# A change to a kernel

A Trainium2 kernel in Tile. Each change is traced through the code before it is run; then its result is given, and at the end why.

## The inputs

The reference program's inputs, by name, type and shape:

~~~text
L0_attn_x: float32 [4, 512, 1024]
L0_ffn_W_base: float32 [1024, 1024]
L0_ffn_b_base: float32 [1024]
L0_ffn_W_gate: float32 [8, 1024]
L0_ffn_A: float32 [8, 16, 1024]
L0_ffn_B: float32 [8, 1024, 16]
L1_attn_wq_a: float32 [256, 1024]
L1_attn_q_a_ln_w: float32 [256]
L1_attn_wq_b: float32 [4096, 256]
L1_attn_wkv_a: float32 [128, 1024]
L1_attn_kv_a_ln_w: float32 [64]
L1_attn_wkv_b: float32 [6144, 64]
L1_attn_wo: float32 [1024, 4096]
L1_ffn_W: float32 [1024, 1024]
L1_ffn_b: float32 [1024]
L1_ffn_A: float32 [8, 16, 1024]
L1_ffn_B: float32 [8, 1024, 16]
L1_ffn_router_W: float32 [8, 1024]
L1_ffn_router_b: float32 [8]
~~~

## The kernel

This version passes the check below. Parts that the changes do not touch are left out, as marked.

~~~python
import math
from contextlib import ExitStack
import concourse.bass as bass
import concourse.tile as tile
from concourse import mybir
from concourse.masks import make_causal_mask, make_identity
from concourse._compat import with_exitstack
F32 = mybir.dt.float32
FR = mybir.dt.float32r
AF = mybir.ActivationFunctionType
ALU = mybir.AluOpType
AX = mybir.AxisListType
PSUM = bass.MemoryType.PSUM
DRAM = bass.MemoryType.DRAM
P = 128
NB, S, D = 4, 512, 1024
NT = NB * S // P
TPB = S // P
ND = D // P
E, R = 8, 16
ER = E * R
H, NOPE, ROPE, VD, KVR, QR = 32, 64, 64, 128, 64, 256
HG = 8
NG = H // HG
HQ = 4
# ... lines 26 to 33 left out
W1B = (ER + D) // 4
KINDS = ("b11", "t1", "t2", "b22", "t3", "b21", "t4")
@with_exitstack
def block_kernel(ctx: ExitStack, tc: tile.TileContext, a: dict, out: bass.AP):
    nc = tc.nc
    V, A, G, T = nc.vector, nc.scalar, nc.gpsimd, nc.tensor
    const = ctx.enter_context(tc.tile_pool(name="const", bufs=1))
    small = ctx.enter_context(tc.tile_pool(name="small", bufs=3))
    dram = ctx.enter_context(tc.tile_pool(name="scratch", bufs=1, space=DRAM))
# ... lines 43 to 53 left out
    epsilons = {}
    for eps in (1e-5, 1e-6):
        epsilons[eps] = const.tile([P, 1], F32, name=f"eps{len(epsilons)}")
# ... lines 57 to 68 left out
    def f32(t):
        return t.bitcast(F32)
    def rsqrt(v, n, eps, name="y2", bufs=3):
        root = small.tile([P, n], F32, name="root")
        A.activation(root, v, AF.Sqrt, bias=epsilons[eps])
        y = small.tile([P, n], F32, name="y")
        V.reciprocal(y, root)
        t = small.tile([P, n], F32, name="nt")
        V.scalar_tensor_tensor(out=t, in0=y, scalar=-0.5, in1=y, op0=ALU.mult, op1=ALU.mult)
        V.scalar_tensor_tensor(out=t, in0=v, scalar=eps, in1=t, op0=ALU.add, op1=ALU.mult)
        y2 = small.tile([P, n], F32, name=name, bufs=bufs)
        V.scalar_tensor_tensor(out=y2, in0=t, scalar=1.5, in1=y, op0=ALU.add, op1=ALU.mult)
        return y2
    def statistics(xs, tag="", bufs=3, junk=()):
        n = len(xs)
        mv = small.tile([P, n, 2], F32, name=f"mv{tag}", bufs=bufs)
        for k, xt in enumerate(xs):
            if k < len(junk):
                nm = small.tile([P, 1], F32, name="nm")
                A.activation(junk[k], xt, AF.Identity, scale=-1.0 / D, accum_out=nm)
                sq = small.tile([P, 1], F32, name="sq")
                A.activation(junk[k], xt, AF.Square, bias=nm, accum_out=sq)
                V.tensor_scalar(mv[:, k, 0:1], nm, -1.0, None, ALU.mult)
                V.tensor_scalar(mv[:, k, 1:2], sq, 1.0 / D, None, ALU.mult)
                continue
            st = small.tile([P, 2, 6], F32, name="st")
            for c in range(2):
                V.bn_stats(st[:, c, :], xt[:, c * 512 : (c + 1) * 512])
            V.bn_aggr(mv[:, k, :], st)
        return mv, rsqrt(mv[:, :, 1], n, 1e-5, f"rstd{tag}", bufs)
    def normalise(dst, xt, mv, rstd, k):
        return V.tensor_scalar(dst, xt, mv[:, k, 0:1], rstd[:, k : k + 1], ALU.subtract, ALU.mult)
# ... lines 101 to 103 left out
    def matmul3(ps, ah, al, bh, bl, start, stop, **kw):
        T.matmul(ps, lhsT=al, rhs=bh, start=start, stop=False, **kw)
        T.matmul(ps, lhsT=ah, rhs=bl, start=False, stop=False, **kw)
        T.matmul(ps, lhsT=ah, rhs=bh, start=False, stop=stop, **kw)
    def transposed(h, pools, ptp, sums=None):
# ... lines 109 to 111 left out
        for half in range(2):
# ... lines 113 to 116 left out
            part = slice(half * 4, half * 4 + 4)
# ... lines 118 to 126 left out
    def load_split(pool, stage, src, shape, name, eng=None):
# ... lines 128 to 134 left out
    GA, GB = 20, 12
    NQA, NQ = GA // 4, NGR // 4
    wpools, aside = ExitStack(), ExitStack()
    with tc.tile_pool(name="a_hTB", bufs=1) as hTBp, tc.tile_pool(name="a_WB", bufs=GB // 4) as WBp, \
            tc.tile_pool(name="a_work", bufs=2) as wk:
# ... lines 140 to 176 left out
        def mix(q, w, j, psp):
            ps = psp.tile([P, 4, P], F32, name="ps")
# ... lines 179 to 181 left out
            xs = xv[:, j, 4 * q : 4 * q + 4]
            V.tensor_tensor(xs, xs, ps.rearrange("p g (n l) -> p g n l", n=NB), ALU.add)
        psA, psB = ExitStack(), ExitStack()
        with tc.tile_pool(name="a_hB", bufs=1) as hBp, tc.tile_pool(name="a_hA", bufs=2) as hAp:
# ... lines 186 to 189 left out
            with tc.tile_pool(name="a_pt", bufs=NQ - NQA, space=PSUM, side="right") as ptp:
                for j in range(TPB):
                    hA = hAp.tile([P, GA, P], F32, name="hA")
                    xs = [x[:, n * TPB + j, :] for n in range(NB)]
                    mv, rstd = statistics(xs, junk=[junk] * (1 + j % 2))
# ... lines 195 to 199 left out
                    for q in range(NQ):
                        pt = ptp.tile([P, 4, P], F32, name="pt")
                        for g in range(4 * q, 4 * q + 4):
                            src = hA[:, g, :] if g < GA else hB[j][:, g - GA, :]
# ... lines 204 to 206 left out
                    for g in range(GA):
                        T.matmul(gA[g // 4][:, g % 4, :], lhsT=hA[:, g, :], rhs=hA[:, g, :],
                                 start=(j == 0 and g % 4 == 0), stop=(j == TPB - 1),
                                 skip_group_check=True)
# ... lines 211 to 228 left out
        with tc.tile_pool(name="a_ps", bufs=4, space=PSUM) as psp:
# ... lines 230 to 248 left out
    def base(hts, w, cols, pop, part):
        hh, hl = hts
        po = []
        for c0, c1 in cols[part]:
            ps = pop.tile([P, 512], F32, name="po")
            for ch in range(ND):
                wh, wl = w[ch]
# ... lines 256 to 259 left out
    def weigh(po, rw, ptp, wk):
        hw = wk.tile([P, E, R], F32, name="hw")
# ... lines 262 to 266 left out
        hwl = wk.tile([P, P], FR, name="hwl")
        split_psum(hwh, hwl, pt[:, 0, :])
        return hwh, hwl
    def finish(xt, po, hw, cols, bt, to=None):
        at = 0
        first = cols[-1][1] - D
        for s, (c0, c1) in enumerate(cols):
            skip = first if s == 0 else 0
            n = c1 - c0 - skip
            matmul3(po[s][:, skip : c1 - c0], hw[0], hw[1], bt[0][:, at : at + n],
                    bt[1][:, at : at + n], start=False, stop=True, skip_group_check=True)
            done = V.tensor_tensor(xt[:, at : at + n], xt[:, at : at + n],
                                   po[s][:, skip : c1 - c0], ALU.add)
            if to is not None:
                nc.sync.dma_start(out=to[:, at : at + n], in_=xt[:, at : at + n])
            at += n
        return done
    LAST = slice(2, 3)
    order = [n * TPB + j for j in range(TPB) for n in range(NB)]
    x_d = [[dram.tile([P, 512], F32, name=f"x_d{t}_{k}") for k in range(2)] for t in range(NT)]
    rawp = ctx.enter_context(tc.tile_pool(name="raw", bufs=1))
    NA = QR + KVR + ROPE
    wA = []
    def split_shared(pool, ch):
        r = rawA[:, ch * NA : (ch + 1) * NA]
        h, l = (pool.tile([P, NA], FR, name=f"wA{ch}{k}") for k in "hl")
# ... lines 293 to 299 stand in the diff
        for k in range(2):
            nc.sync.dma_start(out=room[:, 2 * k * W1B : 2 * (k + 1) * W1B],
                              in_=a["w1"][c + k * ND // 2][:, 2 * s * W1B : 2 * (s + 1) * W1B])
# ... lines 303 to 312 stand in the diff
            nc.sync.dma_start(
                out=w1_d[kind, s][:, :, c, :],
# ... lines 315 to 320 stand in the diff
    stats1, hts1, c1 = {}, {}, ExitStack()
    order1 = order[:1] + [1, 2] + [t for t in order[1:] if t not in (1, 2, 3)]
    order1.insert(6, 3)
    def turn1(s, ptp):
        h = hp1.tile([P, D], F32, name="h")
        n, j = divmod(order1[s], TPB)
        normalise(h, x[:, order1[s], :], *stats1[j], n)
        return transposed(h, (hTh1, hTl1), ptp)
    with tc.tile_pool(name="b_h", bufs=2) as hp, tc.tile_pool(name="b_hTh", bufs=2) as hTh, \
            tc.tile_pool(name="b_hTl", bufs=2) as hTl, tc.tile_pool(name="b_w", bufs=1) as bwp, \
            tc.tile_pool(name="b_work", bufs=2) as wk, \
            tc.tile_pool(name="b_pt", bufs=2, space=PSUM) as ptp, \
            tc.tile_pool(name="b_po", bufs=6, space=PSUM) as pop:
        with tc.tile_pool(name="b_stB", bufs=1) as stage:
            b0h, b0l = load_split(bwp, stage, a["b0T"], [P, D], "b0", G)
        bias0 = broadcast_rows(bwp, a["b0"], D, "bias0")
        def route(lg):
            def best(values):
                m = small.tile([P, 1], F32, name="best")
                V.tensor_reduce(m, values, AX.X, ALU.max)
                eq = wk.tile([P, E], F32, name="eq")
                V.scalar_tensor_tensor(out=eq, in0=values, scalar=m, in1=rank,
                                       op0=ALU.is_equal, op1=ALU.mult)
                k = small.tile([P, 1], F32, name="key")
                V.tensor_reduce(k, eq, AX.X, ALU.max)
                one = wk.tile([P, E], F32, name="one")
# ... lines 347 to 350 left out
            V.scalar_tensor_tensor(out=rest, in0=one1, scalar=NEG, in1=lg, op0=ALU.mult, op1=ALU.add)
            m2, one2 = best(rest)
            e2 = small.tile([P, 1], F32, name="e2")
            V.tensor_tensor(e2, m2, m1, ALU.subtract)
            A.activation(e2, e2, AF.Exp)
            w1 = small.tile([P, 1], F32, name="w1")
            V.tensor_scalar(w1, e2, 1.0, None, ALU.add)
            V.reciprocal(w1, w1)
            w2 = small.tile([P, 1], F32, name="w2")
            V.tensor_tensor(w2, e2, w1, ALU.mult)
            rw = wk.tile([P, E], F32, name="rw")
            V.tensor_scalar(rw, one1, w1, None, ALU.mult)
            V.scalar_tensor_tensor(out=rw, in0=one2, scalar=w2, in1=rw, op0=ALU.mult, op1=ALU.add)
            return rw
        def routed(po):
            lg = wk.tile([P, E], F32, name="lg")
            V.tensor_copy(lg, po[0][:, ER : ER + E])
            return route(lg)
        def turn0(s):
            t = order[s]
            h = hp.tile([P, D], F32, name="h")
            with tc.high_priority() if s < 2 else ExitStack():
                normed.append(normalise(h, x[:, t, :], *stats0[s // NB], s % NB))
            return transposed(h, (hTh, hTl), ptp)
        normed = []
# ... lines 376 to 388 stand in the diff
                po[s + 1] = base(hts[s + 1], w0, W0_COLS, pop, slice(0, 1))
            q, k = divmod(s, NB)
            hw = weigh(po[s], routed(po[s]), ptp, wk) if s + 1 < NT else hw_last
            if s + 1 < NT:
                po[s + 1] += base(hts[s + 1], w0, W0_COLS, pop, slice(1, 2))
            if k == 1 and q + 1 < TPB:
                with tc.issue_after(normed[1].ins):
                    stats0[q + 1] = statistics([x[:, n * TPB + q + 1, :] for n in range(NB)])
            if s + 2 < NT:
                hts[s + 2] = turn0(s + 2)
            if s == NT - 1:
                hts1[1] = turn1(1, ptp)
            G.tensor_tensor(x[:, t, :], x[:, t, :], bias0, ALU.add)
            if s == NT - 2:
                hw_last = weigh(po[s + 1], routed(po[s + 1]), ptp, wk)
            if s + 1 < NT:
                po[s + 1] += base(hts[s + 1], w0, W0_COLS, pop, LAST)
            if s == NT - 2:
# ... lines 407 to 410 left out
                hts1[0] = turn1(0, ptp)
            done = finish(x[:, t, :], po.pop(s), hw, W0_COLS, (b0h, b0l))
# ... lines 413 to 428 left out
    slots = [ctx.enter_context(tc.tile_pool(name="slots", bufs=1))] * 2
    attn = ExitStack()
    cc = attn.enter_context(tc.tile_pool(name="c_const", bufs=1))
    wqp = attn.enter_context(tc.tile_pool(name="c_wq", bufs=2))
    inp = attn.enter_context(tc.tile_pool(name="c_in", bufs=2))
    qp = attn.enter_context(tc.tile_pool(name="c_q", bufs=2))
# ... lines 435 to 439 left out
    def fetch_query(qd):
        hs = slice(qd * HQ, (qd + 1) * HQ)
# ... lines 442 to 457 left out
    def prepare_query(fetched, psp, name="po"):
        pe, wqn, wk_ = fetched
        wh = wqp.tile([P, 2, HQ, P], FR, name="wqh")
        wl = wqp.tile([P, 2, HQ, P], FR, name="wql")
        A.copy(wh[:, :, :, NOPE:P], pe)
        G.tensor_tensor(wl[:, :, :, NOPE:P], pe, f32(wh[:, :, :, NOPE:P]), ALU.subtract)
        ps = psp.tile([P, 2, HQ, KVR], F32, name=name)
# ... lines 465 to 471 left out
        return slots[k].tile([P, ND * W1B], F32, name="slot" + "ABC"[k])
# ... lines 473 to 486 left out
    queries, probs, pTs, contexts, wouts = {}, {}, {}, {}, {}
    lo_, hi_, mid = slice(NOPE, NOPE + 32), slice(NOPE + 32, P), slice(NOPE, P)
    def query(u, psp, name):
        g, b, i = units[u]
        wh, wl = wqs[2 * g + i // HQ]
        q = batches[g, b][0]
        ps = psp.tile([P, S], F32, name=name)
# ... lines 494 to 497 left out
    def rotate_query(u):
        ps = queries[u]
        f = qp.tile([P, S], F32, name="qf")
        A.copy(f, ps)
        t2 = qp.tile([P, S], F32, name="t2", bufs=1)
# ... lines 503 to 515 left out
    with tc.tile_pool(name="c1_w", bufs=1, side="right") as wap, \
            tc.tile_pool(name="c1_work", bufs=2) as wk, \
            tc.tile_pool(name="c1_pt", bufs=2, space=PSUM) as ptp, \
# ... lines 519 to 530 left out
        def project(s, hts):
            hh, hl = hts
            pq = pqp.tile([P, NA], F32, name="pq")
            for ch in range(ND):
                matmul3(pq, hh[:, ch, :], hl[:, ch, :], wA[ch][0], wA[ch][1],
                        start=(ch == 0), stop=(ch == ND - 1))
            j = order1[s] % TPB
            ss = small.tile([P, 2], F32, name="ss")
            junk = wk.tile([P, QR], F32, name="junk")
            A.activation(junk, pq[:, 0:QR], AF.Square, scale=QR ** -0.5, accum_out=ss[:, 0:1])
            A.activation(junk[:, 0:KVR], pq[:, QR : QR + KVR], AF.Square, scale=KVR ** -0.5,
                         accum_out=ss[:, 1:2])
            rs = rsqrt(ss, 2, 1e-6)
            qn = wk.tile([P, QR], F32, name="qn")
            kf = wk.tile([P, P], F32, name="kf")
            A.mul(qn, pq[:, 0:QR], rs[:, 0:1])
            V.scalar_tensor_tensor(out=kf[:, 0:KVR], in0=pq[:, QR : QR + KVR],
                                   scalar=rs[:, 1:2], in1=kvlnw, op0=ALU.mult, op1=ALU.mult)
            pe = QR + KVR
            half = ROPE // 2
            t1 = wk.tile([P, ROPE], F32, name="kt1")
            V.tensor_tensor(t1, pq[:, pe : pe + ROPE], ropeN[:, 0, j, :], ALU.mult)
            t2 = wk.tile([P, ROPE], F32, name="kt2")
            V.tensor_tensor(t2[:, 0:half], pq[:, pe + half : pe + ROPE],
                            ropeN[:, 1, j, 0:half], ALU.mult)
            V.tensor_tensor(t2[:, half:ROPE], pq[:, pe : pe + half],
                            ropeN[:, 1, j, half:ROPE], ALU.mult)
            V.tensor_tensor(kf[:, KVR:P], t1, t2, ALU.add)
            return qn, kf
        def keep(s, qk):
            qn, kf = qk
            b, j = divmod(order1[s], TPB)
            at = slice(j * P, (j + 1) * P)
# ... lines 564 to 604 left out
    slots.append(ctx.enter_context(tc.tile_pool(name="slotC", bufs=1, side="right")))
    with ExitStack() as c2:
        wup = c2.enter_context(tc.tile_pool(name="c2_wout", bufs=1, side="right"))
        cxp = c2.enter_context(tc.tile_pool(name="c2_cx", bufs=2, side="right"))
        xsp = c2.enter_context(tc.tile_pool(name="c2_x", bufs=5, side="right"))
        pso = c2.enter_context(tc.tile_pool(name="c2_pso", bufs=1, space=PSUM, side="right"))
# ... lines 611 to 619 left out
        OF = {3: 0, 2: 512, 1: 896, 0: 1152}
# ... lines 621 to 625 left out
        def divisors(u, rs2):
# ... lines 627 to 631 left out
            for k in range(P // 32):
                at = slice(k * 32, (k + 1) * 32)
# ... lines 634 to 640 left out
        def scores(u):
            g, b, i_ = units[u]
            f, h, l = queries.pop(u)
            _, kT, kF, _ = batches[g, b]
# ... lines 645 to 650 left out
            for i in range(TPB - 1, -1, -1):
# ... lines 652 to 655 left out
                else:
                    at = slice((i - 1) * P, i * P)
                    matmul3(ps[:, 0:n], h[:, at], l[:, at], kT[:, 0, 0:n], kT[:, 1, 0:n],
                            start=True, stop=True)
                to = p[:, OF[i] : OF[i] + n]
# ... lines 661 to 684 left out
        def context(u):
            g, b, i = units[u]
            k = batches[g, b][3]
            if i == 0:
                contexts[g, b] = cxp.tile([P, HG // 2, S], F32, name="cx")
# ... lines 690 to 699 left out
        def project(g, b, behind):
            cx, w = contexts.pop((g, b)), wouts[g]
            def add(name, a0, a1, op):
                t = cxp.tile([P, HG // 4, P], F32, name=name, bufs=1)
                V.tensor_tensor(t, a0, a1, op)
                return t
            def split(src):
                h = cxp.tile([P, HG // 4, P], FR, name="cxh", bufs=3)
                l = cxp.tile([P, HG // 4, P], FR, name="cxl", bufs=3)
                A.copy(h, src)
                G.tensor_tensor(l, src, f32(h), ALU.subtract)
                return h, l
            for j in range(0, TPB, 2):
                a11, a12, a21, a22 = (cx[:, k : k + HG // 4, t * P : (t + 1) * P]
                                      for t in (j, j + 1) for k in (0, HG // 4))
                at, xs = {}, {}
                for t, k in ((0, 0), (1, 1), (0, 1), (1, 0)):
                    at[t, k] = x_d[b * TPB + j + t][k]
                    xs[t, k] = xsp.tile([P, 512], F32, name="xs")
                    nc.sync.dma_start(out=xs[t, k], in_=at[t, k])
                s1 = add("s1", a21, a22, ALU.add)
                parts = [split(a11), split(s1)]
                s2 = add("s2", s1, a11, ALU.subtract)
                s4 = add("s4", a12, s2, ALU.subtract)
                s3 = add("s1", a11, a21, ALU.subtract)
                later = [s2, s4, s3, a12, a22]
                banks = {}
                for kind, bank, start, to, last in (
                        ("b11", 0, True, (0, 0), False), ("t1", 1, True, (1, 1), False),
                        ("t2", 0, False, (0, 1), False), ("b22", 1, False, (0, 1), True),
                        ("t3", 0, False, (1, 1), True), ("b21", 1, True, (0, 0), True),
                        ("t4", 0, False, (1, 0), True)):
                    bank = "ab"[(bank + j // 2) % 2]
                    advance(behind)
                    if start:
                        banks[bank] = pso.tile([P, 512], F32, name=f"po{bank}")
                    h, l = parts.pop(0)
                    if later:
                        parts.append(split(later.pop(0)))
                    for c, (wh, wl) in enumerate(w[kind]):
                        matmul3(banks[bank], h[:, c, :], l[:, c, :], wh, wl,
                                start=start and c == 0, stop=c == HG // 4 - 1,
# ... lines 742 to 749 stand in the diff
                        nc.sync.dma_start(out=at[to], in_=xs[to])
                    yield
        def fetch_output(g, pr):
            room = slot(2)
            wo = [room[:, k * D : (k + 1) * D] for k in range(2)]
            for k in range(2):
                nc.sync.dma_start(out=wo[k], in_=a["woT"][g * HG + 2 * pr + k])
            wv = room[:, 2 * D : 2 * D + 2 * KVR].rearrange("p (k d) -> p k d", k=2)
            nc.sync.dma_start(out=wv, in_=a["wv"][:, g * HG + 2 * pr : g * HG + 2 * pr + 2, :])
            return wo, wv
        def prepare_output(g, fetched):
            wouts[g] = {}
            room = raw()[:, 0 : 6 * 512].rearrange("p (k n) -> p k n", k=6)
            prs = [c + k for c in range(HG // 4) for k in (0, HG // 4)]
            def block(n, half, to):
                nonlocal fetched
                wo, wv = fetched
                po = pso.tile([P, 512], F32, name="po" + "ab"[half])
                for k in range(2):
                    T.matmul(po[k * KVR : (k + 1) * KVR, :], lhsT=wv[:, k, :],
                             rhs=wo[k][:, half * 512 : half * 512 + 512], start=True, stop=True)
                A.copy(room[:, to, :], po)
                if half and n + 1 < len(prs):
                    fetched = fetch_output(g, prs[n + 1])
            def keep(kind, at, less=None):
                src = room[:, at, :]
                if less is not None:
                    a0, a1 = less
# ... lines 778 to 783 left out
            def steps():
# ... lines 785 to 806 left out
                yield
                keep("b11", 5)
                yield
                keep("t1", 5, (0, 5))
                yield
                keep("b22", 3)
                yield
                keep("t2", 4, (3, 5))
                yield
                keep("t3", 0, (3, 0))
                yield
                keep("b21", 1)
                yield
                keep("t4", 1, (1, 4))
                yield
            return steps()
        def advance(gen, n=1):
            for _ in range(n):
                if gen is not None:
                    next(gen, None)
        w1, xo, w1p = {}, {}, []
        def load_w1(kind, s, k=None):
            shape = [P, 2, ND // 2, W1B]
            if k is None:
                w = w1p[s].tile(shape, FR, name=f"w{kind}{s}")
# ... lines 832 to 845 stand in the diff
                    nc.sync.dma_start(out=tiles[t][:, k * 512 : (k + 1) * 512], in_=x_d[2 * q + t][k])
        filler = None
        cx = behind = None
        for u in range(NU + 3):
            B, i = divmod(u - 3, HG)
            g, b = divmod(B, NB)
            if i == 0 and B > 0:
                filler = project(*divmod(B - 1, NB), behind)
            per = ((4, 1, 0) if i % 2 else (1, 1, 0)) if b else (1, 2, 0) if i >= HG // 2 else (3, 3, 1)
            if B == 0:
                per = (0, 0, 2)
            if b == 0 and i == (HG // 2 if g else 0) and g < NG:
                behind = filler = prepare_output(g, wo_raw)
            sc = scores(u) if u < NU else iter(())
            tn = turn(u - 1) if 0 < u <= NU else iter(())
            if u >= 3 and u % 2:
                cx = context(u - 3)
            advance(sc)
            advance(sc)
            advance(cx)
            advance(filler, per[0])
            if u + 1 < NU:
                split_query(u + 1)
            advance(sc)
            advance(sc)
            advance(tn)
            advance(tn)
            advance(filler, per[1])
            if u < NU:
                g, b, i = units[u]
                if (b, i) == (NB - 1, 3) and g + 1 < NG:
                    wqs[2 * g + 2] = prepare_query(wq_raw, pso, "pob")
                if (b, i) == (0, 0) and g > 0:
                    wqs[2 * g + 1] = prepare_query(wq_raw, pso, "pob")
# ... lines 880 to 882 left out
                rotate_query(u + 2)
            advance(filler, per[2])
            advance(tn)
            if u < NU:
                g, b, i = units[u]
                if i == 2 and u + HG < NU:
                    nx = units[u + HG]
                    batches[nx[:2]] = load_batch(*nx[:2])
                if b == 0 and i == 0:
                    wo_raw = fetch_output(g, 0)
                if (b, i) in ((NB - 1, 0), (NB - 1, 4)) and g + 1 < NG:
# ... lines 894 to 917 stand in the diff
        def fetch_x(q):
# ... lines 919 to 933 stand in the diff
                pt = ptp.tile([P, 4, P], F32, name="pt")
                for c in range(4):
                    ch = half * 4 + c
                    T.transpose(pt[:, c, :], hs[q][t][:, ch * P : (ch + 1) * P], ident)
                blocks[t, half] = abp.tile([P, ND // 2, P], F32, name=f"a{t}{half}")
                A.copy(blocks[t, half], pt)
                r0, r1 = max(Q_START - j * P, 0), min(Q_END - j * P, P)
                if r0 < r1:
                    if half == 0:
# ... lines 943 to 961 stand in the diff
                s2 = add("s2", s1, a11, ALU.subtract)
                yield split(s2)
                s4 = add("s4", a12, s2, ALU.subtract)
                yield split(s4)
# ... lines 966 to 1013 stand in the diff
        V.tensor_tensor(s, sums[1], sums[2], ALU.add)
        V.tensor_tensor(s, s, sums[3], ALU.add)
        V.tensor_scalar(s, s, 1.0 / (Q_END - Q_START), None, ALU.mult)
        part = wk.tile([P, E, ND], F32, name="part")
        V.tensor_tensor(part, rwT, s.rearrange("p c o -> p o c").to_broadcast([P, E, ND]), ALU.mult)
        each = small.tile([P, E], F32, name="each")
# ... lines 1020 to 1025 stand in the diff
        V.tensor_reduce(nmx, lg, AX.X, ALU.max, negate=True)
# ... lines 1027 to 1039 stand in the diff
            ps = lop.tile([P, 512], F32, name="lo")
            matmul3(ps, *hw[q, t], bt1[0][:, at], bt1[1][:, at], start=True, stop=True)
            V.tensor_tensor(xo[q][t][:, at], xo[q][t][:, at], ps, ALU.add)
            if (q % 2, t) != (1, 1):
# ... lines 1044 to 1125 stand in the diff
    def corr_dim(r):
        return dim * math.log(orig_max / (r * 2 * math.pi)) / (2 * math.log(base))
    low = max(math.floor(corr_dim(beta_fast)), 0)
    high = min(math.ceil(corr_dim(beta_slow)), dim - 1)
    hi = high + 0.001 if low == high else float(high)
    ramp = np.clip((np.arange(dim // 2, dtype=np.float32) - low) / (hi - low), 0.0, 1.0)
    keep = 1.0 - ramp
    extra = 1.0 / base ** (np.arange(0, dim, 2, dtype=np.float32) / dim)
    inter = extra / factor
    inv_freq = inter * (1.0 - keep) + extra * keep
    freqs = np.outer(np.arange(seq_len, dtype=np.float32), inv_freq)
    emb = np.concatenate([freqs, freqs], axis=-1)
    return np.cos(emb).astype(np.float32), np.sin(emb).astype(np.float32)
def _laid_out(i):
    import numpy as np
    even_odd = np.concatenate([np.arange(0, ROPE, 2), np.arange(1, ROPE, 2)])
    half = ROPE // 2
    cos, sin = _cos_sin(S)
    by_tile = lambda t: t.reshape(TPB, P, ROPE).transpose(1, 0, 2)
    signed = np.concatenate([-sin[:, :half], sin[:, half:]], axis=1)
    signed_T = np.concatenate([sin[:, :half], -sin[:, half:]], axis=1)
# ... lines 1147 to 1149 left out
    chunks = lambda w: w.T.reshape(ND, P, -1)
# ... lines 1151 to 1189 left out
~~~

## The check

Each version is built for the chip and then run in the instruction-level simulator with its race detector on. The run must end, and the outputs must be finite and agree with the reference within bounds. A version can fail by a data race, a semaphore race, a deadlock, NaN or inf, wrong values, a read of memory that it has not written, or a refusal by the build. The simulator fills memory that was never written with NaN and refuses most reads of bytes that still belong to an earlier tile. Tile gives a tile its slot at its first write; tiles of one tag take their slots in the order in which the code first writes them, while other ready work may be reordered; a deadlock over slots is found when the kernel is built.

## Change 1, to the kernel above

~~~diff
--- before.py
+++ after.py
@@ -293,7 +293,9 @@
         A.copy(h, r)
         G.tensor_tensor(l, r, f32(h), ALU.subtract)
         wA.append((h, l))
-    w1_d = {(kind, s): dram.tile([P, 1 + (kind[0] == "t"), ND // 2, W1B], F32,
+    whole = [(kind, s) for kind in KINDS for s in range(2)
+             if kind[0] == "b" and (s or kind == "b11")]
+    w1_d = {(kind, s): dram.tile([P, 2 - ((kind, s) in whole), ND // 2, W1B], F32,
                                  name=f"w1_{kind}{s}") for kind in KINDS for s in range(2)}
     def fetch_w1(room, u):
         c, s = divmod(u, 2)
@@ -303,10 +305,15 @@
     def prepare_w1(room, u):
         c, s = divmod(u, 2)
         b11, b12, b21, b22 = (room[:, k * W1B : (k + 1) * W1B] for k in range(4))
-        for n, (kind, to, a0, a1) in enumerate((("t1", b11, b12, b11), ("t3", b12, b22, b12),
-                                                ("t2", b22, b22, b11), ("t4", b21, b21, b22))):
-            V.tensor_tensor(to, a0, a1, ALU.subtract)
-            n = 4 + 2 * ((4 * u + n) % 3)
+        for kind, to, a0, a1 in (("t1", b11, b12, b11), ("b22", b22, None, None),
+                                 ("t3", b12, b22, b12), ("t2", b22, b22, b11),
+                                 ("b21", b21, None, None), ("t4", b21, b21, b22)):
+            if (kind, s) in whole:
+                continue
+            if a0 is not None:
+                V.tensor_tensor(to, a0, a1, ALU.subtract)
+            n = 4 + 2 * (len(kept) % 3)
+            kept.append((kind, s, c))
             h, l = (room[:, (n + k) * W1B : (n + k + 1) * W1B].bitcast(FR) for k in range(2))
             A.copy(h, to)
             G.tensor_tensor(l, to, f32(h), ALU.subtract)
@@ -315,6 +322,7 @@
                 in_=room[:, n * W1B : (n + 2) * W1B].rearrange("p (k n) -> p k n", k=2))
         if u + 1 < ND:
             fetch_w1(room, u + 1)
+    kept = []
     firstp = ctx.enter_context(tc.tile_pool(name="c_wA0", bufs=1))
     def raw():
         return rawp.tile([P, ND * NA], F32, name="raw")
@@ -376,13 +384,12 @@
         hts = {0: turn0(0), 1: turn0(1)}
         po = {0: base(hts[0], w0, W0_COLS, pop, slice(0, 3))}
         room1 = raw()
-        for kind in ("b11", "b22", "b21"):
+        for kind, s in whole:
             row, col = int(kind[1]) - 1, int(kind[2]) - 1
-            for s in range(2):
-                nc.sync.dma_start(
-                    out=w1_d[kind, s][:, 0],
-                    in_=a["w1"][row * ND // 2 : (row + 1) * ND // 2, :,
-                                (2 * s + col) * W1B : (2 * s + col + 1) * W1B].rearrange("c p n -> p c n"))
+            nc.sync.dma_start(
+                out=w1_d[kind, s][:, 0],
+                in_=a["w1"][row * ND // 2 : (row + 1) * ND // 2, :,
+                            (2 * s + col) * W1B : (2 * s + col + 1) * W1B].rearrange("c p n -> p c n"))
         fetch_w1(room1, 0)
         for s, t in enumerate(order):
             if s + 1 < NT:
@@ -742,8 +749,7 @@
                                 skip_group_check=True)
                         if c + 1 < HG // 4:
                             yield
-                    with tc.high_priority() if (g, b) == (NG - 1, NB - 1) else ExitStack():
-                        V.tensor_tensor(xs[to], xs[to], banks[bank], ALU.add)
+                    V.tensor_tensor(xs[to], xs[to], banks[bank], ALU.add)
                     if last and (g, b) == (NG - 1, 0):
                         V.bn_stats(stats_d[j + to[0]][:, to[1], :], xs[to])
                     if last:
@@ -832,14 +838,15 @@
             else:
                 w = slots[k].tile(shape, FR, name="slot" + "ABC"[k])
             w1[kind, s] = w
-            if kind[0] == "t":
+            if (kind, s) in whole:
+                nc.sync.dma_start(out=f32(w)[:, 1], in_=w1_d[kind, s][:, 0])
+            else:
                 nc.sync.dma_start(out=f32(w), in_=w1_d[kind, s])
-            else:
-                nc.sync.dma_start(out=f32(w)[:, 1], in_=w1_d[kind, s][:, 0])
-        def split_w1(kind, s, eng):
+        def split_w1(kind, s, cs, eng):
             w = w1[kind, s]
-            A.copy(w[:, 0], f32(w)[:, 1])
-            eng.tensor_tensor(w[:, 1], f32(w)[:, 1], f32(w)[:, 0], ALU.subtract)
+            for c in cs:
+                A.copy(w[:, 0, c], f32(w)[:, 1, c])
+                eng.tensor_tensor(w[:, 1, c], f32(w)[:, 1, c], f32(w)[:, 0, c], ALU.subtract)
         def load_x(q, tiles):
             for t in range(2):
                 for k in range(2):
@@ -894,24 +901,23 @@
                     wq_raw = fetch_query(2 * g + 2 + i // 4)
                 if (g, b) == (NG - 1, NB - 1) and i == 1:
                     late = raw()
-                    xo[0] = [late[:, (t + 1) * D : (t + 2) * D] for t in range(2)]
-                    load_x(0, xo[0])
+                    hs = {0: [late[:, (t + 1) * D : (t + 2) * D] for t in range(2)]}
+                    load_x(0, hs[0])
                     nc.sync.dma_start(out=late[:, 0:D], in_=a["b1T"])
                 if (g, b) == (NG - 1, NB - 1) and i in (4, 5):
                     load_w1("t" + "12"[i - 4], 0, (0, 2)[i - 4])
         heads.close()
         attn.close()
         advance(filler, 3)
-        filler = project(NG - 1, NB - 1, None)
-        advance(filler, 3)
         dp = ctx.enter_context(ExitStack())
+        dp.enter_context(tc.manual_schedule(engines={e.engine for e in (T, V, A, G)}))
         w1p += [dp.enter_context(tc.tile_pool(name="d_w0", bufs=1))]
-        hp = dp.enter_context(tc.tile_pool(name="d_h", bufs=1))
         abp = dp.enter_context(tc.tile_pool(name="d_a", bufs=1))
         splits = dp.enter_context(tc.tile_pool(name="d_split", bufs=3))
+        hp = dp.enter_context(tc.tile_pool(name="d_h", bufs=1))
         ptp = dp.enter_context(tc.tile_pool(name="d_pt", bufs=2, space=PSUM))
         NP = NT // 2
-        hs, blocks, sums, stats = {}, {}, {}, {}
+        blocks, sums, roots, offs = {}, {}, {}, {}
         def fetch_h(q):
             hs[q] = [hp.tile([P, D], F32, name=f"h{t}") for t in range(2)]
             load_x(q, hs[q])
@@ -919,15 +925,28 @@
             xo[q] = [xop.tile([P, D], F32, name=f"xo{t}") if q % 2 else
                      late[:, (t + 1) * D : (t + 2) * D] for t in range(2)]
             load_x(q, xo[q])
+        def root(mv, n):
+            r = small.tile([P, n], F32, name="root")
+            A.activation(r, mv[:, :, 1], AF.Sqrt, bias=epsilons[1e-5])
+            return mv, r
+        def scales(mv, r, n, tiles):
+            v = mv[:, :, 1]
+            y = small.tile([P, n], F32, name="y")
+            V.reciprocal(y, r)
+            t = small.tile([P, n], F32, name="nt")
+            V.scalar_tensor_tensor(out=t, in0=y, scalar=-0.5, in1=y, op0=ALU.mult, op1=ALU.mult)
+            V.scalar_tensor_tensor(out=t, in0=v, scalar=1e-5, in1=t, op0=ALU.add, op1=ALU.mult)
+            y2 = small.tile([P, n], F32, name="y2d")
+            V.scalar_tensor_tensor(out=y2, in0=t, scalar=1.5, in1=y, op0=ALU.add, op1=ALU.mult)
+            off = small.tile([P, n], F32, name="off")
+            V.scalar_tensor_tensor(out=off, in0=mv[:, :, 0], scalar=-1.0, in1=y2, op0=ALU.mult,
+                                   op1=ALU.mult)
+            for k, s in enumerate(tiles):
+                offs[s] = y2[:, k : k + 1], off[:, k : k + 1]
         def norm(q, t):
-            s = 2 * q + t
-            (mv, rstd), k = stats[s]
-            if q:
-                return normalise(hs[q][t], hs[q][t], mv, rstd, k)
-            off = small.tile([P, 1], F32, name="off")
-            V.scalar_tensor_tensor(out=off, in0=mv[:, k, 0:1], scalar=-1.0, in1=rstd[:, k : k + 1],
-                                   op0=ALU.mult, op1=ALU.mult)
-            A.activation(hs[0][t], xo[0][t], AF.Identity, bias=off, scale=rstd[:, k : k + 1])
+            h = hs[q][t]
+            scale, off = offs[2 * q + t]
+            A.activation(h, h, AF.Identity, bias=off, scale=scale)
         def turn1(q, half):
             for t in range(2):
                 j = (2 * q + t) % TPB
@@ -943,19 +962,9 @@
                         sums[j] = small.tile([P, ND, 1], F32, name=f"sum{j}")
                     V.tensor_reduce(sums[j][:, half * 4 : half * 4 + 4, :], pt[:, :, r0:r1], AX.X,
                                     ALU.add)
-        def operands():
-            def add(name, a0, a1, op):
-                t = abp.tile([P, ND // 2, P], F32, name=name)
-                V.tensor_tensor(t, a0, a1, op)
-                return t
-            def split(src):
-                h = splits.tile([P, ND // 2, P], FR, name="ah")
-                l = splits.tile([P, ND // 2, P], FR, name="al")
-                A.copy(h, src)
-                G.tensor_tensor(l, src, f32(h), ALU.subtract)
-                return h, l
-            for q in (0, *range(NP)):
-                a11, a12, a21, a22 = (blocks[k] for k in ((0, 0), (0, 1), (1, 0), (1, 1)))
+        def operands(quads, add, split):
+            for quad in quads:
+                a11, a12, a21, a22 = quad()
                 yield split(a11)
                 s1 = add("s1", a21, a22, ALU.add)
                 yield split(s1)
@@ -966,48 +975,101 @@
                 yield split(add("s1", a11, a21, ALU.subtract))
                 yield split(a12)
                 yield split(a22)
-        LOADS = ("b11", "b22", "b21", "t1", "t2", "t3", "t4")
-        for kind in LOADS[:3]:
-            load_w1(kind, 0)
-        hs[0] = [hp.tile([P, D], F32, name=f"h{t}") for t in range(2)]
+        def adder(pool, width):
+            def add(name, a0, a1, op):
+                t = pool.tile([P, width, P], F32, name=name, bufs=1)
+                V.tensor_tensor(t, a0, a1, op)
+                return t
+            return add
+        def splitter(pool, width, name):
+            def split(src):
+                h = pool.tile([P, width, P], FR, name=f"{name}h", bufs=3)
+                l = pool.tile([P, width, P], FR, name=f"{name}l", bufs=3)
+                A.copy(h, src)
+                G.tensor_tensor(l, src, f32(h), ALU.subtract)
+                return h, l
+            return split
+        STEPS = (("b11", 0, True, (0, 0), False), ("t1", 1, True, (1, 1), False),
+                 ("t2", 0, False, (0, 1), False), ("b22", 1, False, (0, 1), True),
+                 ("t3", 0, False, (1, 1), True), ("b21", 1, True, (0, 0), True),
+                 ("t4", 0, False, (1, 0), True))
+        load_w1("b11", 0)
+        cx, w = contexts.pop((NG - 1, NB - 1)), wouts[NG - 1]
+        def quad_of(j):
+            return lambda: (cx[:, k : k + HG // 4, t * P : (t + 1) * P]
+                            for t in (j, j + 1) for k in (0, HG // 4))
+        outs = operands([quad_of(j) for j in range(0, TPB, 2)], adder(cxp, HG // 4),
+                        splitter(cxp, HG // 4, "cx"))
+        ops = operands([lambda: (blocks[k] for k in ((0, 0), (0, 1), (1, 0), (1, 1)))] * (NP + 1),
+                       adder(abp, ND // 2), splitter(splits, ND // 2, "a"))
+        parts = []
+        queue = [next(outs), next(outs)]
+        at, xs, banks = {}, {}, {}
+        def fetch_last(j):
+            for t, k in ((0, 0), (1, 1), (0, 1), (1, 0)):
+                at[j + t, k] = x_d[(NB - 1) * TPB + j + t][k]
+                xs[j + t, k] = xsp.tile([P, 512], F32, name="xs")
+                nc.sync.dma_start(out=xs[j + t, k], in_=at[j + t, k])
+        fetch_last(0)
         mv = small.tile([P, TPB, 2], F32, name="mv")
         for s in range(TPB):
             V.bn_aggr(mv[:, s, :], stats_d[s])
-        mv = mv, rsqrt(mv[:, :, 1], TPB, 1e-5, "rstd")
-        stats.update({s: (mv, s) for s in range(TPB)})
-        advance(filler, 3)
-        norm(0, 0)
-        norm(0, 1)
-        advance(filler, 4)
-        for k in range(3):
-            if k < 2:
-                turn1(0, k)
-            if k < 2:
-                split_w1(LOADS[k], 0, (G, V)[k])
-            advance(filler, 4)
-            if k:
-                load_w1("t" + "34"[k - 1], 0, (1, None)[k - 1])
-        ops = operands()
-        parts = [next(ops), next(ops)]
-        advance(filler, 28)
+        for n in range(14):
+            j, (kind, bank, start, (t, k), last) = n // 7 * 2, STEPS[n % 7]
+            bank = "ab"[(bank + j // 2) % 2]
+            h, l = queue.pop(0)
+            if n < 12:
+                queue.append(next(outs))
+            if start:
+                banks[bank] = pso.tile([P, 512], F32, name=f"po{bank}")
+            for c, (wh, wl) in enumerate(w[kind]):
+                matmul3(banks[bank], h[:, c, :], l[:, c, :], wh, wl, start=start and c == 0,
+                        stop=c == HG // 4 - 1, skip_group_check=True)
+            if n == 0:
+                mv, r = root(mv, TPB)
+            to = xs[j + t, k]
+            V.tensor_tensor(to, to, banks[bank], ALU.add)
+            if last:
+                nc.sync.dma_start(out=at[j + t, k], in_=to)
+            if n == 0:
+                scales(mv, r, TPB, range(TPB))
+            if n in (1, 2):
+                norm(0, n - 1)
+            if n in (3, 4):
+                turn1(0, n - 3)
+            if n == 3:
+                fetch_last(2)
+                load_w1("b22", 0)
+            if n == 4:
+                fetch_x(0)
+            if n in (6, 7, 8, 9):
+                split_w1("b11", 0, (n - 6,), G)
+            if n == 7:
+                load_w1("t3", 0, 1)
+            if n == 9:
+                load_w1("b21", 0)
+            if n == 11:
+                load_w1("t4", 0)
+            if n in (11, 12):
+                parts.append(next(ops))
     w1p += [dp.enter_context(tc.tile_pool(name="d_w1", bufs=1, side="right"))]
     w1r = dp.enter_context(tc.tile_pool(name="d_c", bufs=1, side="right"))
     xop = dp.enter_context(tc.tile_pool(name="d_x", bufs=1, side="right"))
     wk = dp.enter_context(tc.tile_pool(name="d_work", bufs=2, side="right"))
     acc = dp.enter_context(tc.tile_pool(name="d_acc", bufs=1, space=PSUM))
     lop = dp.enter_context(tc.tile_pool(name="d_lo", bufs=2, space=PSUM))
-    for kind in LOADS[:4]:
+    for kind in ("b11", "b22", "b21", "t1"):
         load_w1(kind, 1)
+    fetch_h(1)
+    load_w1("t2", 1)
     bias1 = broadcast_rows(w1r, a["b1"], D, "bias1")
     rwT = w1r.tile([P, E, ND], F32, name="rwT")
     nc.sync.dma_start(out=rwT, in_=a["rwT"])
     rb = broadcast_rows(w1r, a["rb"], E, "rb")
+    for kind in ("t3", "t4"):
+        load_w1(kind, 1)
     ones = w1r.tile([P, P], F32, name="ones")
-    G.memset(ones, 1.0)
-    load_w1("t2", 1)
-    fetch_h(1)
-    for kind in LOADS[5:]:
-        load_w1(kind, 1)
+    V.memset(ones, 1.0)
     bt1 = [w1r.tile([P, D], FR, name=f"b1{k}") for k in "hl"]
     def mixture(sums):
         s = small.tile([P, ND, 1], F32, name="s")
@@ -1020,6 +1082,7 @@
         V.tensor_reduce(each, part, AX.X, ALU.add)
         pr = ptp.tile([P, 4, P], F32, name="pt")
         T.matmul(pr[:, 0, 0:E], lhsT=ones, rhs=each, start=True, stop=True)
+        yield
         lg = small.tile([P, E], F32, name="lg1")
         V.tensor_tensor(lg, pr[:, 0, 0:E], rb, ALU.add)
         nmx = small.tile([P, 1], F32, name="nmx1")
@@ -1027,13 +1090,14 @@
         ex = small.tile([P, E], F32, name="ex1")
         den = small.tile([P, 1], F32, name="den1")
         A.activation(ex, lg, AF.Exp, bias=nmx, accum_out=den)
+        yield
         rden = small.tile([P, 1], F32, name="rden1")
         V.reciprocal(rden, den)
         rw = wk.tile([P, E], F32, name="rw1")
         V.tensor_scalar(rw, ex, rden, LORA_SCALE, ALU.mult, ALU.mult)
-        return rw
+        yield rw
     out_v = out.rearrange("(t p) d -> p t d", p=P)
-    inputs, rw, hw, banks = {}, {}, {}, {}
+    inputs, rw, hw = {}, {}, {}
     def lora(q, t):
         for k in range(2):
             at = slice(k * 512, (k + 1) * 512)
@@ -1044,82 +1108,101 @@
                 nc.sync.dma_start(out=out_v[:, 2 * q + t, at], in_=xo[q][t][:, at])
     def weighed(q, t):
         hw[q, t] = weigh([inputs[q][:, t, :]], rw[q // 2], ptp, wk)
-    def biased(q):
-        for t in range(2):
-            G.tensor_tensor(xo[q][t], xo[q][t], bias1, ALU.add)
-    STEPS = (("b11", 0, True, (0, 0)), ("t1", 1, True, (1, 1)), ("t2", 0, False, (0, 1)),
-             ("b22", 1, False, (0, 1)), ("t3", 0, False, (1, 1)), ("b21", 1, True, (0, 0)),
-             ("t4", 0, False, (1, 0)))
-    def product(q, step, problems):
-        kind, bank, start, (t, half) = STEPS[step]
+    def biased(q, t):
+        G.tensor_tensor(xo[q][t], xo[q][t], bias1, ALU.add)
+    def product(q, step, s, h, l):
+        kind, bank, start, (t, half), _ = STEPS[step]
         bank = (bank + q) % 2
+        if start:
+            banks[s, bank] = acc.tile([P, W1B], F32, name=f"acc{s}{bank}")
+        ps, w = banks[s, bank], w1[kind, s]
+        for c in range(ND // 2):
+            matmul3(ps, h[:, c, :], l[:, c, :], w[:, 0, c, :], w[:, 1, c, :],
+                    start=start and c == 0, stop=c == ND // 2 - 1, skip_group_check=True)
+        skip = 0
+        at = (2 * s + half) * W1B - (ER if s or half else 0)
+        if (s, half) == (0, 1):
+            at, skip = W1B, ER
+            to = inputs[q][:, t, :]
+            if kind in ("t1", "t2"):
+                V.tensor_copy(to, ps[:, 0:ER])
+            else:
+                V.tensor_tensor(to, to, ps[:, 0:ER], ALU.add)
+        to = xo[q][t][:, at : at + W1B - skip]
+        V.tensor_tensor(to, to, ps[:, skip:W1B], ALU.add)
+        if kind == "t4" and q % 2:
+            at = slice(0, 2 * W1B - ER) if s == 0 else slice(2 * W1B - ER, D)
+            nc.sync.dma_start(out=out_v[:, 2 * q + 1, at], in_=xo[q][1][:, at])
+    def operand():
         h, l = parts.pop(0)
         if (more := next(ops, None)) is not None:
             parts.append(more)
-        for s in problems:
-            if start:
-                banks[s, bank] = acc.tile([P, W1B], F32, name=f"acc{s}{bank}")
-            ps, w = banks[s, bank], w1[kind, s]
-            for c in range(ND // 2):
-                matmul3(ps, h[:, c, :], l[:, c, :], w[:, 0, c, :], w[:, 1, c, :],
-                        start=start and c == 0, stop=c == ND // 2 - 1, skip_group_check=True)
-            skip = 0
-            at = (2 * s + half) * W1B - (ER if s or half else 0)
-            if (s, half) == (0, 1):
-                at, skip = W1B, ER
-                to = inputs[q][:, t, :]
-                if kind in ("t1", "t2"):
-                    V.tensor_copy(to, ps[:, 0:ER])
-                else:
-                    V.tensor_tensor(to, to, ps[:, 0:ER], ALU.add)
-            to = xo[q][t][:, at : at + W1B - skip]
-            with tc.high_priority() if len(problems) == 1 else ExitStack():
-                V.tensor_tensor(to, to, ps[:, skip:W1B], ALU.add)
-            if kind == "t4" and q % 2:
-                at = slice(0, 2 * W1B - ER) if s == 0 else slice(2 * W1B - ER, D)
-                nc.sync.dma_start(out=out_v[:, 2 * q + 1, at], in_=xo[q][1][:, at])
+        return h, l
+    inputs[0] = wk.tile([P, 2, ER], F32, name="inputs")
+    for step in range(7):
+        product(0, step, 0, *operand())
+        if step in (3, 4):
+            split_w1("b11", 1, ((0, 1), (2, 3))[step - 3], V)
+        if step > 4:
+            split_w1("b22", 1, (step - 5,), V)
+    mix = None
     for q in range(NP):
-        inputs[q] = wk.tile([P, 2, ER], F32, name="inputs")
+        if q:
+            inputs[q] = wk.tile([P, 2, ER], F32, name="inputs")
         odd, more = q % 2, q + 1 < NP
-        if q == 0:
-            for step in range(7):
-                product(0, step, (0,))
+        for step in range(7):
+            h, l = operand()
+            if q == 0 and step < 2:
+                split_w1("b22", 1, (step + 2,), V)
+            if q == 0 and 2 <= step < 4:
+                split_w1("b21", 1, ((0, 1), (2, 3))[step - 2], V)
+            if more and q + 1 >= TPB // 2:
                 if step == 1:
-                    split_w1("b21", 0, G)
-                if step > 3:
-                    split_w1(LOADS[step - 4], 1, (V, G, V)[step - 4])
-        for step in range(7):
-            if step == 6 and odd:
-                lora(q, 1)
-            if step == 1 and more and q + 1 >= TPB // 2:
-                st = statistics(hs[q + 1], "d")
-                stats.update({2 * (q + 1) + t: (st, t) for t in range(2)})
-            if step in (1, 2) and more:
-                norm(q + 1, step - 1)
-            product(q, step, (0, 1) if q else (1,))
-            if step == 0 and odd:
+                    mv = small.tile([P, 2, 2], F32, name="mvd")
+                if step in (1, 2):
+                    st = small.tile([P, 2, 6], F32, name="st")
+                    for c in range(2):
+                        V.bn_stats(st[:, c, :], hs[q + 1][step - 1][:, c * 512 : (c + 1) * 512])
+                    V.bn_aggr(mv[:, step - 1, :], st)
+                if step == 2:
+                    mv, r = root(mv, 2)
+                if step == 3:
+                    scales(mv, r, 2, range(2 * q + 2, 2 * q + 4))
+            if more and step in (3, 4):
+                norm(q + 1, step - 3)
+            if odd and step in (0, 1):
+                rw[q // 2] = next(mix, None) or rw.get(q // 2)
+            if odd and step == 1:
                 weighed(q - 1, 0)
                 weighed(q - 1, 1)
-            if step in (1, 2) and odd:
-                lora(q - 1, step - 1)
-            if step in (3, 4) and more:
-                turn1(q + 1, step - 3)
-            if step == 3 and more:
+            if odd and step in (4, 5):
+                weighed(q, step - 4)
+            if step in (2, 4) and q:
+                biased(q, step == 2)
+            if step in (2, 4) and q == 1:
+                biased(0, step == 2)
+            if q:
+                product(q, step, 0, h, l)
+            if odd and step == 6:
+                lora(q, 1)
+            product(q, step, 1, h, l)
+            if odd and step in (2, 3):
+                lora(q - 1, step - 2)
+            if odd and step == 5:
+                lora(q, 0)
+            if more and step in (4, 5):
+                turn1(q + 1, step - 4)
+            if more and step == 4:
                 fetch_x(q + 1)
-            if step == 4 and q + 2 < NP:
+            if step == 5 and q + 2 < NP:
                 fetch_h(q + 2)
-            if step == 6 and q == 0:
-                biased(0)
-                A.copy(bt1[0], late[:, 0:D])
-                V.tensor_tensor(bt1[1], late[:, 0:D], f32(bt1[0]), ALU.subtract)
-            if step == 5 and more:
-                biased(q + 1)
-            if step in (4, 5) and odd:
-                weighed(q, step - 4)
-            if step == 5 and odd:
-                lora(q, 0)
-            if step == 5 and not odd:
-                rw[q // 2] = mixture(sums)
+            if not odd and step == 6:
+                mix = mixture(sums)
+                next(mix)
+            if q == 0 and step in (5, 6):
+                at = slice((step - 5) * 512, (step - 4) * 512)
+                A.copy(bt1[0][:, at], late[:, at])
+                V.tensor_tensor(bt1[1][:, at], late[:, at], f32(bt1[0][:, at]), ALU.subtract)
 def _cos_sin(seq_len, dim=ROPE, base=10000.0, factor=128.0, beta_fast=32.0, beta_slow=1.0,
              orig_max=2048):
     import numpy as np
~~~

### Trace

1. Hunks, in the diff's order.
   - `w1_d`: `whole` = (b11,0), (b11,1), (b22,1), (b21,1) get one plane, the others two.
   - `prepare_w1`: six kinds, staging index from `len(kept) % 3`.
   - First-load DMAs now run only over `whole`.
   - `project` loses a priority block.
   - `load_w1`/`split_w1`: chosen by `whole`, split per chunk.
   - `hs[0]` becomes slices of `late`. Its former `hp` tile goes.
   - `tc.manual_schedule` covers T, V, A, G. Pool `d_h` moves.
   - `root`/`scales`/`norm` are new, with `y2d` and `off` in `small`.
   - `operands(quads, add, split)`, `adder` and `splitter` replace the local helpers.
   - A 14-step loop does the last output projection inline (tags `poa`/`pob`, `xs`, `cxh`/`cxl`).
   - Weight loads are reordered, and `ones` is set by V.
   - `mixture` is a generator. `product` takes one `s`. The main loop moves `norm`, `turn1`, `biased`, `lora` and the splits.

2. `prepare_w1`, can an overwrite reach a kept block? Order: t1 puts b12-b11 in b11. b22 is copied out untouched. t3 puts b22-b12 in b12. t2 puts b22-t1 in b22. b21 is copied out, then t4 puts b21-t2 in b21. Each kind holds its proper value. W1B is 288 and the highest staging end is (8+2)*288 = 2880 of 3072 columns. `kept` is bound before any visible call.

3. Do planes and loads match? A whole kind has one plane, and `load_w1` puts `[:, 0]` into `f32(w)[:, 1]`. For the rest, including (b22,0) and (b21,0), two prepared planes fill `w`. Splits: (b11,0) chunks 0..3 at n = 6..9. (b11,1) at first-pass steps 3 and 4, first used at q=0 step 0. (b22,1) chunks 0,1 at steps 5 and 6, then 2,3 at q=0 steps 0 and 1, used at step 3. (b21,1) at steps 2 and 3, used at step 5. Every split precedes its read in code order.

4. `late`: `norm(0, t)` normalises in place at n = 1, 2. `turn1(0, 0)` and `turn1(0, 1)` read at n = 3, 4. `fetch_x(0)` follows at n = 4 and refills the same slices; Tile orders that write after the transposes. For q even `xop` is not evaluated, so its later definition does no harm.

5. The 14-step loop: `queue` starts with two operands, n < 12 appends twelve, and 14 are popped. With `bufs=3`, operand n+2 takes the buffer of operand n-1, whose matmuls are already issued. The yields a11, s1, s2, s4, s3, a12, a22 match b11, t1, t2, b22, t3, b21, t4. At j=2 the bank letters swap, as in `project`. No cycle shows here.

6. `ops` for q=0: at n = 11 and 12 `parts.append(next(ops))` makes #0 and #1. `turn1(0, 0)` and `turn1(0, 1)` ran at n = 3, 4, so all four `blocks` exist. The first pass pops #0..#6 and appends #2..#8. #7 calls `quad()` again and finds the same q=0 blocks, as intended.

7. Does the third `quad()` find q=1's blocks? In loop q=0, step s pops #(7+s) and appends #(9+s). Each quad yields seven, so #14 is the first of q=1 and is made at step 5, by `h, l = operand()` at the top of the body. `turn1(q + 1, step - 4)` stands at the bottom under `step in (4, 5)`: half 0 at step 4, half 1 at the end of step 5. The old code had `if step in (3, 4) and more:`, so half 1 was ready before step 5's append.

8. What does `quad()` return at that point? The unpacking into `a11, a12, a21, a22` happens at once. a11 = `blocks[0, 0]` and a21 = `blocks[1, 0]` are q=1's tiles. a12 = `blocks[0, 1]` and a22 = `blocks[1, 1]` are still q=0's tile objects. The generator keeps them for #14..#20.

9. Is the result only stale values, or a wait? `abp` has `bufs=1`, and `blocks[t, half] = abp.tile(..., name=f"a{t}{half}")` gives a01 and a11 one slot each. At step 5 `turn1(1, 1)` traces `A.copy(blocks[t, half], pt)`, the first write of the new a01, which needs the old a01's slot. The old a01 is released only after all its accessors. Those now include `s4 = add("s4", a12, s2, ...)` for #17 and `yield split(a12)` for #19, made in q=1 at steps 1 and 3. `split` begins with `A.copy(h, src)` on ScalarE.

10. Can reordering rescue it? `manual_schedule(engines=...)` names A, and the split's `A.copy` comes later in A's order than the new a01's `A.copy`. The first waits for the slot, the release waits for the second, and the second stands behind the first. Even if ScalarE could reorder, `cxh`-like tags `ah`/`al` with three buffers tie #19 to the matmuls of #16. #16 is s2 = s1 - a11 with s1 = a21 + a22, and its `ah` buffer comes only after earlier products. The old a11 is likewise read by #15's s1 and by #20. So the slot cycle stands, on the first trip (q=0 step 5), on every schedule that keeps A's order.

11. Remaining places. `mixture`: `next(mix)` at even step 6, None at odd step 0, `rw` at odd step 1, before `weighed`. `scales` for q+1 is issued at step 3 before `norm`. For q < 3 `offs` comes from `stats_d` for tiles 0..7. `lora(q, 0)` at step 5 follows `weighed(q, 0)` at step 4. The space sum cannot be formed from the printed lines.

12. Forecast: the pull of q+1's operands one step ahead of `turn1(q + 1, 1)` leaves reads of old single-slot tiles behind the first write of their successors. The cycle is certain and is met when the kernel is built. Wrong values would follow only if the slot wait did not exist, so a deadlock over slots ranks first.

Verdict before the run: it deadlocks (chance of passing: 4 in 100).

### Result

The version deadlocked.

~~~text
DeadlockException: Deadlock detected!
Tile a01_18774 (needed by I-18775, InstTensorCopy from kernel.py::958) is waiting for a slot of tag 'a01' (without tag= or offset=, a tile's tag is its name) of pool 'd_a' (bufs=1); all of that tag's slots are held by a01_18274.
Tile h0_19161 (needed by I-19163, InstDMACopy from kernel.py::853) is waiting for a slot of tag 'h0' (without tag= or offset=, a tile's tag is its name) of pool 'd_h' (bufs=1); all of that tag's slots are held by h0_18785.
Tile h1_19162 (needed by I-19165, InstDMACopy from kernel.py::853) is waiting for a slot of tag 'h1' (without tag= or offset=, a tile's tag is its name) of pool 'd_h' (bufs=1); all of that tag's slots are held by h1_18786.
Tile xo0_19418 (needed by I-19420, InstDMACopy from kernel.py::853) is waiting for a slot of tag 'xo0' (without tag= or offset=, a tile's tag is its name) of pool 'd_x' (bufs=1); all of that tag's slots are held by xo0_18745.
Tile xo1_19419 (needed by I-19422, InstDMACopy from kernel.py::853) is waiting for a slot of tag 'xo1' (without tag= or offset=, a tile's tag is its name) of pool 'd_x' (bufs=1); all of that tag's slots are held by xo1_18746.
If the tiles on a line above must be live at the same time, raise bufs= for their tag or give some of them another tag.
  line 1269, in kernel: with _tile.TileContext(nc) as tc:
~~~

## Trying a fix

Steps 7 to 9 found it: `a01_18774`, needed by I-18775, waits on `a01_18274`. Transposing both halves at step 4 closes it. Two order slips are also mended: `lora(0, 0)` stores before `biased(0, 0)`, and odd `q`'s `t4` store with `s` 0 precedes `lora(q, 1)`.

~~~diff
--- before.py
+++ after.py
@@ -1180,10 +1180,10 @@
             if step in (2, 4) and q:
                 biased(q, step == 2)
-            if step in (2, 4) and q == 1:
+            if step in (1, 2) and q == 1:
                 biased(0, step == 2)
+            if odd and step == 6:
+                lora(q, 1)
             if q:
                 product(q, step, 0, h, l)
-            if odd and step == 6:
-                lora(q, 1)
             product(q, step, 1, h, l)
             if odd and step in (2, 3):
@@ -1191,6 +1191,7 @@
             if odd and step == 5:
                 lora(q, 0)
-            if more and step in (4, 5):
-                turn1(q + 1, step - 4)
+            if more and step == 4:
+                turn1(q + 1, 0)
+                turn1(q + 1, 1)
             if more and step == 4:
                 fetch_x(q + 1)
~~~

Operand #13, the last reader of the old blocks, is traced at the top of step 4, so both halves may overwrite there, and #14 at step 5 finds four new blocks. Bias and `lora` now precede their stores. No tile is added. Four `pt` tiles pass through two slots, each read at once by its copy. The remaining risk is a later fault that the deadlock hid, in the left-out lines or the space. Chance of passing: 80 in 100.

The patched version passed the check.

The run confirms that the three edits, in two hunks, pass together; it was not run on a chip, and no run tested any edit alone, so the two order mends rest on the printed code. The patch cures the slot fault. It gives up spreading q+1's two halves over steps 4 and 5. By the printed code, appending the next operand after `turn1` in step 5 would also do; no run tried it.

## Why change 1 failed

The rule, from the Tile description, is that a tile's slot frees only after all its accessors. A generator that binds tile references before the refill adds accessors beyond the successor's first write. With one slot that closes a cycle where those accessors cannot run before that write, as step 10 finds for the copy of #19 on ScalarE. More slots would not mend it: #14 to #20 would still read q=0's blocks for the second half. The earlier kernel was protected by running `turn1` at steps 3 and 4, before #14 was pulled at step 5. The other lines of the message are later fetches, likely stuck behind the first.

On a chip. The build stops while the instructions are being ordered, so no program exists and nothing reaches a chip.

The trace in hindsight. Steps 7 to 9 decided it, and the message bears out the pair of tiles. Step 10 rests on how `manual_schedule` orders ScalarE, which is not printed. Step 11 is false: "For q < 3 `offs` comes from `stats_d` for tiles 0..7". `scales(mv, r, TPB, range(TPB))` has TPB = 4, so it fills tiles 0..3, q = 0 and 1; `scales` at step 3 serves q+1 >= 2. Step 1 is wrong to call `norm` and `off` new: both were there, and the change rewrites `norm` and widens `off`.

Step 11 also passed over two ordering faults. For odd q, `product(q, 6, 0)` sends columns 0 to 447 of `xo[q][1]` before `lora(q, 1)` adds to them. `biased(0, False)` comes at q=1 step 4, after `lora(0, 0)` at step 2 has sent that tile out. The patched version puts both adds before their stores; no run had these faults without the deadlock, so their effect on the check was not seen.

To carry over. When a change moves a producer later in a loop whose operand generator works ahead, number the operands and find where each tile reference is bound: a reference taken before the refill and read after it still names the old tile. With `bufs=1` that read can hold the slot its successor's first write needs, and with more slots it gives old values. Also check each moved add against the DMA that sends its tile out.
